# A change to a kernel

A Trainium2 kernel in raw Bass. Each change is traced through the code before it is run; then its result is given, and at the end why.

## The inputs

The reference program's inputs, by name, type and shape:

~~~text
L0_attn_data: float32 [8, 256, 512]
L0_attn_weight: float32 [512, 512]
L0_attn_mask: int32 [512, 512]
L0_ffn_W: float32 [512, 512]
L0_ffn_bias: float32 [512]
L0_ffn_A: float32 [16, 16, 512]
L0_ffn_Bf: float32 [16, 512, 16]
L0_ffn_coeffs: float32 [16]
L0_ffn_scales: float32 [16]
L1_attn_Wq_down: float32 [512, 64]
L1_attn_Wq_up: float32 [64, 512]
L1_attn_Wq_rope: float32 [512, 8192]
L1_attn_Wkv_down: float32 [512, 64]
L1_attn_Wk_up: float32 [64, 512]
L1_attn_Wv_up: float32 [64, 512]
L1_attn_Wk_rope: float32 [512, 64]
L1_attn_Wo: float32 [512, 512]
L1_ffn_w_gate_up: float32 [2752, 512]
L1_ffn_w_down: float32 [512, 1376]
~~~

## The kernel

This version passes the check below. Parts that the changes do not touch are left out, as marked.

~~~python
import concourse.bass as bass
from concourse import mybir
from contextlib import ExitStack
F32 = mybir.dt.float32
F32R = mybir.dt.float32r
I32 = mybir.dt.int32
ALU = mybir.AluOpType
ACT = mybir.ActivationFunctionType
AXX = mybir.AxisListType.X
P = 128
TOK, D = 2048, 512
NT = TOK // P
G = 4
GT = NT // G
GW = GT * P
DC = D // P
S = 256
# ... lines 18 to 20 left out
NI = -(-I_FF // P)
PW = 3 * D // 2
CW = 3 * D
L0_AT = 8 * CW
H = 128
HD, ROPE = 4, 64
# ... lines 27 to 33 left out
def split_products(nc, out, hi_w, lo_w, hi_x, lo_x, first, last):
    nc.tensor.matmul(out, hi_w, hi_x, start=first, stop=False)
    nc.tensor.matmul(out, lo_w, hi_x, start=False, stop=False)
    return nc.tensor.matmul(out, hi_w, lo_x, start=False, stop=last)
def build(nc, x, wT, mwT, maskT, a_er, b_er, coef, scal, bias, ffw, wdown, wqu, wku, wvu, wrope, wo, out):
    ctx = ExitStack()
    with ctx:
        def sem(name):
            return ctx.enter_context(nc.semaphore(name))
        def sbuf(stack, name, shape, dt):
            return stack.enter_context(nc.sbuf_tensor(name, shape, dt))
        x_mid = nc.dram_tensor("x_mid", (NT, P, D), F32).ap()
        exq = nc.dram_tensor("exq", (H, EX, TOK), F32).ap()
        exk = nc.dram_tensor("exk", (H, EX, TOK), F32).ap()
        att = nc.dram_tensor("att", (H, HD + 1, TOK), F32).ap()
        psum = ctx.enter_context(nc.psum_tensor("psum", [P, 8 * 512], F32))
        def bank(n):
            return psum[:, 512 * n:512 * n + 512]
        ident = sbuf(ctx, "ident", [P, P], F32)
        stat = sbuf(ctx, "stat", [P, GT, 6], F32)
        mv = sbuf(ctx, "mv", [P, GT, 2], F32)
        rstd = sbuf(ctx, "rstd", [P, GT], F32)
        nbias = sbuf(ctx, "nbias", [P, GT], F32)
        veps = sbuf(ctx, "veps", [P, GT], F32)
# ... lines 58 to 70 stand in the diff
        s_scal = sbuf(setup, "s_scal", [P, 2], F32)
        s_bias = sbuf(setup, "s_bias", [1, D], F32)
        s_ones = sbuf(setup, "s_ones", [1, P], F32)
        s_bd = sbuf(setup, "s_bd", [P, P], F32)
        s_cnt = sbuf(setup, "s_cnt", [P, DC * D // MB], F32)
        s_keep = sbuf(setup, "s_keep", [P, DC * D // MB], F32)
        setup.close()
        XTH = sbuf(set_a, "XTH", [P, DC, GW], F32R)
        XTL = sbuf(set_a, "XTL", [P, DC, GW], F32R)
# ... lines 80 to 111 stand in the diff
        b_uph = tuple(X2[:, n // 2, n % 2, :] for n in (1, 2, 3))
        b_upl = tuple(X2[:, n // 2, n % 2, :] for n in (4, 5, 6))
        b_cq, b_ckv = WRH[:, 1, :], WRL[:, 1, :]
        b_eh = X1[:, 0:2, :, :].rearrange("p a b n -> p (a b) n")
        b_el = X1[:, 2:4, :, :].rearrange("p a b n -> p (a b) n")
        set_b.close()
        x_loaded = [sem(f"x_loaded{g}") for g in range(G)]
        loaded = dict((n, sem("loaded_" + n)) for n in ("updates", "bias", "mask", "wT", "mw"))
        setup_done = sem("setup_done")
        wts = dict((n, sem(n)) for n in ("w_ready", "b_ready", "cnt_ready", "cnt_sum", "keep_ready", "upd_done",
                                         "weff_done", "mw_done", "wh_done", "bias_bc", "ident0", "ident_done",
                                         "consts_done"))
        def half(W, n):
            return W[:, L0_AT + n * DC * D:L0_AT + (n + 1) * DC * D]
        with nc.Block() as block:
            @block.sync
            def _(sp):
                for dst, src, signal in ((s_coef[:, :], coef, "updates"), (s_scal[:, :], scal, "updates"),
# ... lines 130 to 132 left out
                    sp.dma_start(dst, src).then_inc(loaded[signal], 16)
# ... lines 134 to 143 left out
            def _(dve):
# ... lines 145 to 150 left out
                nc.vector.tensor_tensor(s_coef[:, :], s_coef[:, :], s_scal[:, :], ALU.mult).then_inc(wts["w_ready"], 1)
                dve.wait_ge(wts["w_ready"], 1)
                for k in range(2):
                    nc.vector.tensor_scalar(s_b[:, k, :], s_b[:, k, :], s_coef[:, k:k + 1], None,
                                            ALU.mult).then_inc(wts["b_ready"], 1)
# ... lines 156 to 184 left out
            def _(pe):
# ... lines 186 to 188 left out
                for c in range(DC):
                    for k in range(2):
                        last = nc.tensor.matmul(bank(c), s_a[:, k, P * c:P * (c + 1)], s_b[:, k, :], start=(k == 0),
                                                stop=(k == 1))
                    last.then_inc(wts["upd_done"], 1)
                nc.tensor.matmul(bank(5), s_ones[:, :], s_bias[:, :], start=True, stop=True).then_inc(wts["bias_bc"], 1)
# ... lines 195 to 197 left out
        NORM = ("stat_step", "waited", "var", "rstd", "stats", "normed", "transposed", "high", "low")
        FFN = ("raw_high", "raw_read", "split", "products", "residual", "gate_up", "gated", "hidden", "hidden_high",
               "hidden_low", "down", "stored")
        def dense_sems(tag, names):
            return dict((n, sem(tag + n)) for n in names)
        def tp_bank(t):
            return bank(4 + (t + 2) % 4)
        def moments(dve, s, n, srcs):
            for t in range(GT):
                nc.vector.bn_stats(stat[:, t, :], srcs[t]).then_inc(s["stat_step"], 1)
            dve.wait_ge(s["stat_step"], n * (2 * GT) + GT)
            dve.sem_inc(s["waited"], 1)
            for t in range(GT):
                nc.vector.bn_aggr(mv[:, t, :], stat[:, t, :]).then_inc(s["stat_step"], 1)
            dve.wait_ge(s["stat_step"], n * (2 * GT) + 2 * GT)
            nc.vector.tensor_scalar(veps[:, :], mv[:, :, 1], EPS, None, ALU.add).then_inc(s["var"], 1)
        def offsets(dve, s, n):
            dve.wait_ge(s["rstd"], n + 1)
            nc.vector.scalar_tensor_tensor(out=nbias[:, :], in0=mv[:, :, 0], scalar=-1.0, in1=rstd[:, :],
                                           op0=ALU.mult, op1=ALU.mult).then_inc(s["stats"], 1)
        def inverse_root(pool, s, n):
            pool.wait_ge(s["var"], n + 1)
            if n > 0:
                pool.wait_ge(s["normed"], GT * n)
            nc.gpsimd.tensor_tensor(rstd[:, :], veps[:, :], minus_half[:, :], ALU.pow).then_inc(s["rstd"], 1)
        def normalise(act, s, n, group, t, src, dst, wait_slot):
            act.wait_ge(s["stats"], group + 1)
            if wait_slot:
                act.wait_ge(s["transposed"], n - 1)
            nc.scalar.activation(dst, src, ACT.Identity, bias=nbias[:, t:t + 1],
                                 scale=rstd[:, t:t + 1]).then_inc(s["normed"], 1)
        def transpose(pe, s, n, t, src, wait_bank):
            pe.wait_ge(s["normed"], n + 1)
            if wait_bank is not None:
                pe.wait_ge(s["low"], wait_bank)
            for c in range(DC):
                last = nc.tensor.transpose(tp_bank(t)[:, P * c:P * (c + 1)], src[:, P * c:P * (c + 1)], ident[:, :])
            last.then_inc(s["transposed"], 1)
        def chunks(ap):
            return ap.rearrange("p (c n) -> p c n", c=DC)
# ... lines 238 to 243 stand in the diff
        def xt(W, t):
            return W[:, :, P * t:P * (t + 1)]
        def xtile(T):
            return X[:, bass.ds(T, 1), :].rearrange("p a d -> p (a d)")
        def linear_pe(pe, s, m, w):
            def product(t):
                pe.wait_ge(s["low"], m + (t + 1))
                if not isinstance(m, int) or m + t >= 4:
                    pe.wait_ge(s["residual"], m + (t - 3))
                for c in range(DC):
                    wh, wl = (half(W, w)[:, D * c:D * (c + 1)] for W in (WH, WL))
                    last = split_products(nc, bank(t), XTH[:, c, P * t:P * (t + 1)], XTL[:, c, P * t:P * (t + 1)], wh,
                                          wl, c == 0, c == DC - 1)
                last.then_inc(s["products"], 1)
# ... lines 258 to 268 left out
        def linear_dve(dve, s, m, n, T, T_later, bias_at):
            dve.wait_ge(s["normed"], m + GT)
            offsets(dve, s, n + 1)
            for t in range(GT):
# ... lines 273 to 275 left out
                else:
                    residual(s, t, T, 0.5, s["acc"])
                    dve.wait_ge(s["acc"], bias_at + (t + 1))
                    nc.vector.tensor_tensor(xtile(T + t), xtile(T + t), bias_half[:, :],
                                            ALU.add).then_inc(s["residual"], 1)
                if t == 2 and T_later is not None:
                    dve.wait_ge(s["residual"], m + 1)
# ... lines 283 to 286 left out
        def residual(s, t, T, factor, signal):
            nc.vector.scalar_tensor_tensor(out=xtile(T + t), in0=bank(t), scalar=factor, in1=xtile(T + t),
                                           op0=ALU.mult, op1=ALU.add).then_inc(signal, 1)
        def gate_up(pe, s, m, g, i):
# ... lines 291 to 295 left out
            for k in range(2):
                for c in range(DC):
                    a = i * CW + k * D + c * P
                    last = split_products(nc, bank(4 + 2 * (i % 2) + k), WH[:, a:a + P], WL[:, a:a + P], XTH[:, c, :],
                                          XTL[:, c, :], c == 0, c == DC - 1)
            last.then_inc(s["gate_up"], 1)
        def down(pe, s, m, g, i, wait_banks):
# ... lines 303 to 306 left out
            for t in range(GT):
                hh, hl = (W[:, i % 2, P * t:P * (t + 1)] for W in (HH, HL))
                last = split_products(nc, bank(t), hh, hl, WH[:, a:a + D], WL[:, a:a + D], i == 0, i == NI - 1)
# ... lines 310 to 344 left out
        def ffn_dve(dve, s, m, g, ln, n, T, T_next, ahead, prior):
            for i in range(NI):
# ... lines 347 to 349 left out
                nc.vector.tensor_tensor(HF[:, :], bank(5 + 2 * (i % 2)), SG[:, :], ALU.mult).then_inc(s["hidden"], 1)
                if ahead and i == 4:
                    dve.wait_ge(s["residual"], prior)
                    moments(dve, s, n, [xtile(T_next + t) for t in range(GT)])
                if ahead and i == 5:
                    dve.wait_ge(s["normed"], ln)
# ... lines 356 to 359 left out
                nc.vector.tensor_tensor(HL[:, i % 2, :], HF[:, :], HH[:, i % 2, :],
                                        ALU.subtract).then_inc(s["hidden_low"], 1)
# ... lines 362 to 370 left out
        def load_pieces(sp, s, todo, raw_in):
            for n, (src, _, width, _) in enumerate(todo):
                if n >= 2:
                    sp.wait_ge(s["raw_read"], n - 1)
                sp.dma_start(RAW[:, n % 2, 0:width], src).then_inc(raw_in[n % 2], 16)
        def split_piece(pool, s, raw_in, n, piece):
            _, a, width, chunk = piece
            raw = RAW[:, n % 2, 0:width]
            pool.wait_ge(raw_in[n % 2], 16 * (n // 2 + 1))
            nc.gpsimd.tensor_scalar(WH[:, a:a + width], raw, 1.0, 1.0, ALU.mult, ALU.mult).then_inc(s["raw_high"], 1)
            pool.wait_ge(s["raw_high"], n + 1)
            nc.gpsimd.tensor_tensor(WL[:, a:a + width], raw, WH[:, a:a + width], ALU.subtract).then_inc(s["raw_read"], 1)
            if chunk is not None:
                pool.wait_ge(s["raw_read"], n + 1)
                pool.sem_inc(s["split"], 1)
        sa = dense_sems("a_", NORM + FFN + ("acc", "consts"))
        raw_in = [sem(f"a_raw_in{n}") for n in range(2)]
        todo = [p for i in range(NI) for p in pieces(i)]
# ... lines 389 to 403 stand in the diff
                for n in range(LG):
                    inverse_root(pool, sa, n + 1)
                    if n * CW < L0_AT:
                        for k in (2 * n, 2 * n + 1):
                            split_piece(pool, sa, raw_in, k, todo[k])
                pool.wait_ge(sa["products"], FF0)
                for k in range(2 * L0_AT // CW, len(todo)):
# ... lines 411 to 416 stand in the diff
                    transpose(pe, sa, t, t, XN[:, t % 2, :], None)
                for layer, w in enumerate(LAYERS):
                    m0 = layer * NT
                    if layer == 0:
                        linear_pe(pe, sa, 0, w)
                    with pe.Fori(int(layer == 0), G) as g:
                        linear_pe(pe, sa, g * GT + m0, w)
                with pe.Fori(0, G - 1) as g:
                    ffn_pe(pe, sa, g * GT + FF0, g, g * GT + (FF0 + GT), True)
# ... lines 426 to 434 stand in the diff
                        linear_act(act, sa, g * GT + m0, g + G * layer, (g + 1) % G * GT)
                with act.Fori(0, G - 1) as g:
                    ffn_act(act, sa, g * GT + FF0, g, g * GT + (FF0 + GT), g + (LG + 1), g * GT + GT, True)
                ffn_act(act, sa, FF0 + NT - GT, G - 1, 0, 0, 0, False)
            @block.vector
            def _(dve):
                dve.wait_ge(setup_done, 3)
                dve.wait_ge(x_loaded[0], 16)
                nc.vector.memset(minus_half[:, :], -0.5).then_inc(sa["consts"], 1)
                dve.wait_ge(sa["consts"], 1)
                moments(dve, sa, 0, [X[:, t, :] for t in range(GT)])
                offsets(dve, sa, 0)
                dve.wait_ge(x_loaded[1], 16)
                moments(dve, sa, 1, [X[:, GT + t, :] for t in range(GT)])
                for t in range(GT):
                    low_half(dve, sa, t, t, xt(XTL, t), xt(XTH, t))
                for g in range(2, G):
                    dve.wait_ge(x_loaded[g], 16)
                for layer, w in enumerate(LAYERS):
                    m0, last = layer * NT, layer == len(LAYERS) - 1
                    bias_at = None if w else (layer // 2) * NT
                    with dve.Fori(0, G - int(last)) as g:
                        linear_dve(dve, sa, g * GT + m0, g + G * layer, g * GT, (g + 2) % G * GT,
                                   None if bias_at is None else g * GT + bias_at)
                    if last:
                        linear_dve(dve, sa, m0 + NT - GT, G * layer + G - 1, NT - GT, None, bias_at + NT - GT)
# ... lines 461 to 473 stand in the diff
        def all_stored(eng):
# ... lines 475 to 506 stand in the diff
                    for r, src in rows:
                        sp.wait_ge(sp1["ex_high" if src is eh else "ex_low"], NEX * g + n + 1)
                        sp.dma_start(ex[32 * c:32 * (c + 1), HD * r:HD * (r + 1), GW * g:GW * (g + 1)],
                                     src.bitcast(F32)).then_inc(ex_stored[n % NSLOT], 16)
# ... lines 511 to 544 stand in the diff
                    if k >= NSLOT:
# ... lines 546 to 633 stand in the diff
        ex_in = [sem(f"m_ex_in{n}") for n in range(G)]
        row_in = [sem(f"m_row_in{n}") for n in range(2)]
        sums_out = [sem(f"m_sums_out{n}") for n in range(G)]
        TURN = 8
        TURNS = UNITS // TURN
        ST = (psum[:, 0:1024], psum[:, 1024:2048])
        MX = (bank(4), bank(5))
        QR = bank(6)
        AUX = bank(7)
        PVO, TR = AUX[:, 0:S], AUX[0:8, S:S + P]
# ... lines 644 to 666 left out
        def sync_step(sp, i, k):
            tg, pair = k % G, i * 2 + k // G
            if active(i, k, 0):
                if tg == 0 and more_pairs(i, k):
                    sp.wait_ge(m["wr_low"], i * 2 + (k // G + 1))
                    sp.dma_start(WRAW[:, (k // G + 1) % 2, :], wrope[bass.ds(i * 2 + (k // G + 1), 1)].rearrange(
                        "a p n -> p (a n)")).then_inc(m["wraw_loaded"], 16)
                wait_unit(sp, m["scores"], i, k, 4, 2, 2)
# ... lines 675 to 706 left out
        def split_rope(pool, i, k, w, n):
            pool.wait_ge(m["wraw_loaded"], (n + 1) * 16)
            if not isinstance(i, int) or TURN * i + k > 0:
                pool.wait_ge(m["q_ps"], count(i, k, 0, 1, 0))
            pool.sem_inc(m["waited"], 1)
            nc.gpsimd.tensor_scalar(WRH[:, w, :], WRAW[:, w, :], 1.0, 1.0, ALU.mult,
                                    ALU.mult).then_inc(m["wr_high"], 1)
            pool.wait_ge(m["wr_high"], n + 1)
            nc.gpsimd.tensor_tensor(WRL[:, w, :], WRAW[:, w, :], WRH[:, w, :], ALU.subtract).then_inc(m["wr_low"], 1)
        def pe_step(pe, i, k):
            tg, w = k % G, k // G
            def maxima(j):
# ... lines 719 to 722 left out
                for q in range(2):
                    last = nc.tensor.matmul(MX[j % 2][:, S * q:S * (q + 1)],
# ... lines 725 to 727 left out
            def queries(cs):
                for c in cs:
                    a = P * c
                    last = split_products(nc, QR, WRH[:, w, a:a + P], WRL[:, w, a:a + P],
# ... lines 732 to 754 left out
            if active(i, k, 3):
# ... lines 756 to 758 left out
                for h in range(2):
                    wait_unit(pe, m["exps"], i, k, 4, 2, h + 1)
                    for b in range(2):
                        for kt in range(2):
# ... lines 763 to 767 left out
                            last = nc.tensor.matmul(o, K2[:, ks], X2[:, t3, h, qs], start=False, stop=True)
                    last.then_inc(m["scores"], 1)
            if active(i, k, 4):
# ... lines 771 to 775 left out
                for kt in range(2):
                    for j in range(4):
                        h, b = j // 2, j % 2
                        last = nc.tensor.matmul(PVO[32 * j:32 * (j + 1), :], VST[:, GT * t4 + 2 * b + kt, h, :],
# ... lines 780 to 782 left out
        def act_step(act, i, k):
# ... lines 784 to 788 left out
            if active(i, k, 0):
# ... lines 790 to 792 left out
                nc.scalar.copy(X2[ROPE:P, tg, 0, :], QR[0:ROPE, :]).then_inc(m["q_high1"], 1)
                nc.scalar.copy(X1[0:ROPE, tg, 1, :], QR[ROPE:P, :])
                nc.scalar.copy(X2[ROPE:P, tg, 1, :], QR[ROPE:P, :]).then_inc(m["q_high"], 1)
# ... lines 796 to 801 left out
        def dve_step(dve, i, k):
# ... lines 803 to 810 left out
            if active(i, k, 0):
                wait_unit(dve, m["q_high1"], i, k, 0, 1, 1)
                nc.vector.tensor_tensor(X2[0:ROPE, tg, 0, :], QR[0:ROPE, :], X1[0:ROPE, tg, 0, :], ALU.subtract)
                wait_unit(dve, m["q_high"], i, k, 0, 1, 1)
                nc.vector.tensor_tensor(X2[0:ROPE, tg, 1, :], QR[ROPE:P, :], X2[ROPE:P, tg, 1, :],
                                        ALU.subtract).then_inc(m["q_low"], 1)
            if active(i, k, 4):
                wait_unit(dve, m["pv"], i, k, 4, 1, 1)
                wait_dma(dve, sums_out, i, k, 8, 64)
                nc.vector.tensor_copy(OSB[:, k % G, :], PVO).then_inc(m["pv_out"], 1)
        with nc.Block() as block:
            @block.sync
            def _(sp):
                sp.dma_start(WRAW[:, 0, :], wrope[0]).then_inc(m["wraw_loaded"], 16)
                project_sync(sp)
                sp.wait_ge(m["ones"], 1)
                steps(sp, sync_step)
                for n in range(G):
# ... lines 829 to 835 stand in the diff
                pool.wait_ge(m["vst_init"], 1)
                nc.gpsimd.memset(VST[:, :, :, HD:HD + 1], 1.0).then_inc(m["vst_init"], 1)
                pool.wait_ge(m["vst_init"], 2)
                pool.wait_ge(sp1["v_copied"], NT)
# ... lines 840 to 846 stand in the diff
            def _(act):
                project_act(act)
                all_stored(act)
                steps(act, act_step)
            @block.tensor
            def _(pe):
# ... lines 853 to 859 stand in the diff
        craw_in = [sem(f"c_raw_in{n}") for n in range(2)]
        wo_cols = [(0, PW), (PW, 2 * PW), (2 * PW, DC * D)]
        ctodo = [(wo[:, a:b], L0_AT + a, b - a, None) for a, b in wo_cols]
        NWO = len(ctodo)
        ctodo += [p for i in range(NI) for p in pieces(i)]
        NUM = (XN[:, 0, :], XN[:, 1, :], SG[:, :])
        DEN = (bias_half[:, :], HF[:, :])
        o = dict((n, sem("o_" + n)) for n in ("zeros", "spread", "recip", "factor", "quotient"))
        num_in = [sem(f"o_num_in{n}") for n in range(3)]
        den_in = [sem(f"o_den_in{n}") for n in range(2)]
        def ot(W, Z, g):
            return Z[:, :, :] if g % 2 == 0 else half(W, 1).rearrange("p (c n) -> p c n", c=DC)
        with nc.Block() as block:
            @block.sync
            def _(sp):
                load_pieces(sp, sc, ctodo, craw_in)
                for g in range(G):
                    sp.wait_ge(sc["residual"], NT + GT * (g + 1))
                    sp.dma_start(out[GT * g:GT * (g + 1)].rearrange("t p d -> p t d"),
                                 X[:, GT * g:GT * (g + 1), :]).then_inc(sc["stored"], 16)
                sp.wait_ge(sc["stored"], 16 * G)
            @block.gpsimd
            def _(pool):
                nc.gpsimd.memset(spread[:, :, :], 0.0).then_inc(o["zeros"], 1)
                pool.wait_ge(o["zeros"], 1)
                for c in range(DC):
                    v = spread[:, c, :].rearrange("p (h d) -> p h d", d=HD)
                    nc.gpsimd.affine_select(out=v, in_=v, compare_op=ALU.not_equal, fill=1.0, base=-c * P // HD,
                                            pattern=[[-1, P // HD], [0, HD]],
                                            channel_multiplier=1).then_inc(o["spread"], 1)
                for k, piece in enumerate(ctodo):
                    if k == NWO + 12:
                        inverse_root(pool, sc, 0)
                    if k == NWO + 2 * L0_AT // CW:
                        pool.wait_ge(sc["products"], NT)
# ... lines 895 to 898 left out
            def _(pe):
# ... lines 900 to 909 left out
                for g in range(G):
                    if g + 1 < G:
                        factors(g + 1)
                    for t in range(GT):
                        if g > 0:
                            pe.wait_ge(sc["residual"], GT * (g - 1) + t + 1)
                        for c in range(DC):
                            if t == 0:
                                pe.wait_ge(sc["low"], DC * g + c + 1)
                                if g == 0:
                                    pe.wait_ge(sc["raw_read"], -(-D * (c + 1) // PW))
                            wh, wl = (half(W, 0)[:, D * c:D * (c + 1)] for W in (WH, WL))
                            last = split_products(nc, bank(t), ot(WH, XTH, g)[:, c, P * t:P * (t + 1)],
                                                  ot(WL, XTL, g)[:, c, P * t:P * (t + 1)], wh, wl, c == 0,
                                                  c == DC - 1)
                        last.then_inc(sc["products"], 1)
# ... lines 926 to 931 left out
            def _(act):
                def load_den(g):
                    if g >= 2:
                        act.wait_ge(o["factor"], DC * (g - 1))
                    act.dma_start(DEN[g % 2], att[:, HD, GW * g:GW * (g + 1)]).then_inc(den_in[g % 2], 16)
                def load_num(n):
                    g, c = n // DC, n % DC
                    if n >= 3:
                        act.wait_ge(sc["low"], n - 2)
                    act.dma_start(NUM[n % 3], att[32 * c:32 * (c + 1), 0:HD, GW * g:GW * (g + 1)]
# ... lines 942 to 946 left out
                for g in range(G):
                    act.dma_start(X[:, GT * g:GT * (g + 1), :], x_mid[GT * g:GT * (g + 1)].rearrange("t p d -> p t d")
                                  ).then_inc(sc["loaded"], 16)
                for n in range(G * DC):
                    g, c = n // DC, n % DC
                    if c == 0 and 1 <= g < G - 1:
                        load_den(g + 1)
                    act.wait_ge(o["quotient"], n + 1)
                    if g >= 2:
                        act.wait_ge(sc["products"], GT * (g - 1))
# ... lines 957 to 965 stand in the diff
            @block.vector
            def _(dve):
                def invert(g):
                    dve.wait_ge(den_in[g % 2], 16 * (g // 2 + 1))
                    nc.vector.reciprocal(DEN[g % 2], DEN[g % 2]).then_inc(o["recip"], 1)
                def add_projection(g, t):
                    dve.wait_ge(sc["products"], GT * g + t + 1)
                    residual(sc, t, GT * g, 1.0, sc["residual"])
                def divide(n):
                    dve.wait_ge(o["factor"], n + 1)
                    dve.wait_ge(num_in[n % 3], 16 * (n // 3 + 1))
                    nc.vector.tensor_tensor(NUM[n % 3], NUM[n % 3], bank(4 + n % DC),
                                            ALU.mult).then_inc(o["quotient"], 1)
                def quotient_low(n):
                    g, c = n // DC, n % DC
                    dve.wait_ge(sc["high"], n + 1)
                    if g >= 2:
                        dve.wait_ge(sc["products"], GT * (g - 1))
                    nc.vector.tensor_tensor(ot(WL, XTL, g)[:, c, :], NUM[n % 3], ot(WH, XTH, g)[:, c, :],
                                            ALU.subtract).then_inc(sc["low"], 1)
                invert(0)
                divide(0)
                for n in range(G * DC):
# ... lines 989 to 994 left out
                    if n == DC:
                        dve.wait_ge(sc["loaded"], 16 * G)
# ... lines 997 to 1000 left out
                dve.wait_ge(sc["residual"], GT)
# ... lines 1002 to 1017 left out
    data = a["L0_attn_data"]
# ... lines 1019 to 1058 left out
~~~

## The check

Each version is built for the chip and then run in the instruction-level simulator with its race detector on. The run must end, and the outputs must be finite and agree with the reference within bounds. A version can fail by a data race, a semaphore race, a deadlock, NaN or inf, wrong values, a read of memory that it has not written, or a refusal by the build. The simulator fills memory that was never written with NaN and refuses most reads of bytes that still belong to an earlier tile. The race detector takes semaphore waits and drains, with what follows from them, as order. Queue order serves between TensorE's matmuls and transposes, except in the row-tile case below; on another engine it does not order a compute instruction's write after an earlier compute instruction's read, whatever the distance. It also counts as data races, when nothing orders them, two engines on one PSUM bank and 32-partition quadrant, reads included; two matmuls from different row tiles of one tiling mode into one bank and quadrant; and two Pool instructions in which different Q7 cores both read or both write the same 16 partitions, the cores being counted from each operand's start partition. A wait on an engine's compute instruction covers its earlier compute instructions. Most reads of SBUF or PSUM bytes last written under another tensor's name are refused, padding included.

## Change 1, to the kernel above

~~~diff
--- before.py
+++ after.py
@@ -58,13 +58,17 @@
         minus_half = sbuf(ctx, "minus_half", [P, GT], F32)
         set_a = ExitStack()
         X = sbuf(set_a, "X", [P, NT, D], F32)
+        bias_half = sbuf(set_a, "bias_half", [P, D], F32)
+        setup = ExitStack()
+        s_mask = sbuf(setup, "s_mask", [P, DC * D], I32)
+        setup.close()
+        RAW = sbuf(set_a, "RAW", [P, 2, CW // 2], F32)
+        spread = sbuf(set_a, "spread", [P, DC, P], F32)
         WH = sbuf(set_a, "WH", [P, NI * CW], F32R)
         WL = sbuf(set_a, "WL", [P, NI * CW], F32R)
-        bias_half = sbuf(set_a, "bias_half", [P, D], F32)
         setup = ExitStack()
         s_wT = sbuf(setup, "s_wT", [P, DC * D], F32)
         s_mw = sbuf(setup, "s_mw", [P, DC * D], F32)
-        s_mask = sbuf(setup, "s_mask", [P, DC * D], I32)
         s_a = sbuf(setup, "s_a", [P, 2, D], F32)
         s_b = sbuf(setup, "s_b", [P, 2, D], F32)
         s_coef = sbuf(setup, "s_coef", [P, 2], F32)
@@ -80,32 +84,30 @@
         HH = sbuf(set_a, "HH", [P, 2, GW], F32R)
         HL = sbuf(set_a, "HL", [P, 2, GW], F32R)
         XN = sbuf(set_a, "XN", [P, 2, D], F32)
-        RAW = sbuf(set_a, "RAW", [P, 2, CW // 2], F32)
-        spread = sbuf(set_a, "spread", [P, DC, P], F32)
         SG = sbuf(set_a, "SG", [P, GW], F32)
         HF = sbuf(set_a, "HF", [P, GW], F32)
         set_a.close()
         set_b = ExitStack()
+        PB = sbuf(set_b, "PB", [P, 2, 4 * 512], F32)
+        X1 = sbuf(set_b, "X1", [P, G, 2, GW], F32R)
+        VST = sbuf(set_b, "VST", [P, NT, 2, 32], F32)
+        WUP = sbuf(set_b, "WUP", [P, 2, D], F32)
+        OSB = sbuf(set_b, "OSB", [P, G, S], F32)
         XAH = sbuf(set_b, "XAH", [P, DC, TOK], F32R)
         XAL = sbuf(set_b, "XAL", [P, DC, TOK], F32R)
         K1 = sbuf(set_b, "K1", [P, 2, TOK], F32R)
         K2 = sbuf(set_b, "K2", [P, TOK], F32R)
-        X1 = sbuf(set_b, "X1", [P, G, 2, GW], F32R)
         X2 = sbuf(set_b, "X2", [P, G, 2, GW], F32R)
         WRH = sbuf(set_b, "WRH", [P, 2, DC * P], F32R)
         WRL = sbuf(set_b, "WRL", [P, 2, DC * P], F32R)
         NM = sbuf(set_b, "NM", [8, 2, P], F32R)
-        PB = sbuf(set_b, "PB", [P, 2, 4 * 512], F32)
         WRAW = sbuf(set_b, "WRAW", [P, 2, DC * P], F32)
-        VST = sbuf(set_b, "VST", [P, NT, 2, 32], F32)
         VA = sbuf(set_b, "VA", [P, NT, D], F32)
-        OSB = sbuf(set_b, "OSB", [P, G, S], F32)
-        WUP = sbuf(set_b, "WUP", [P, 2, D], F32)
         MXS = sbuf(set_b, "MXS", [P, 2, 8], F32)
         b_xn = sbuf(set_b, "b_xn", [P, 2, D], F32)
         b_wdh = sbuf(set_b, "b_wdh", [P, DC, 2 * P], F32R)
         b_wdl = sbuf(set_b, "b_wdl", [P, DC, 2 * P], F32R)
-        b_x = PB[:, :, :].rearrange("p a (t d) -> p a t d", t=GT)
+        b_x = X[:, 0:2 * GT, :].rearrange("p (a t) d -> p a t d", t=GT)
         b_wd = VST[:, :, :, :].rearrange("p a b c -> p (a b c)")
         b_kt = X2[:, 0, 0, :]
         b_up = (WUP[:, 0, :], WUP[:, 1, :], OSB[:, 0:2, :].rearrange("p a b -> p (a b)"))
@@ -238,6 +240,12 @@
         def high_half(act, s, n, t, dst):
             act.wait_ge(s["transposed"], n + 1)
             nc.scalar.copy(dst, chunks(tp_bank(t))).then_inc(s["high"], 1)
+        def first_group(act, s):
+            normalise(act, s, 0, 0, 0, X[:, 0, :], XN[:, 0, :], False)
+            for t in range(GT):
+                if t + 1 < GT:
+                    normalise(act, s, t + 1, 0, t + 1, X[:, t + 1, :], XN[:, (t + 1) % 2, :], t + 1 >= 2)
+                high_half(act, s, t, t, xt(XTH, t))
         def low_half(dve, s, m, t, dst, high):
             dve.wait_ge(s["high"], m + 1)
             nc.vector.tensor_tensor(dst, chunks(tp_bank(t)), high, ALU.subtract).then_inc(s["low"], 1)
@@ -389,15 +397,25 @@
         LAYERS = (0, 1, 0)
         FF0 = len(LAYERS) * NT
         LG = len(LAYERS) * G
+        sb = dense_sems("b_", NORM)
+        sp1 = dict((n, sem("p_" + n)) for n in (
+            "w_loaded", "wd_high", "wd_low", "up_high", "up_low", "c_ps", "k_ps", "c_high", "c_low", "k_high", "k_low",
+            "k_again", "ex_ps", "ex_high", "ex_low", "v_copied"))
+        x_in = [sem(f"x_in{n}") for n in range(2)]
+        ex_stored = [sem(f"ex_stored{n}") for n in range(4)]
         with nc.Block() as block:
             @block.sync
             def _(sp):
                 load_pieces(sp, sa, todo, raw_in)
+                sp.wait_ge(sa["raw_read"], len(todo))
+                sp.wait_ge(sa["residual"], FF0)
+                for dst, src in [(b_wd, wdown)] + [(b_up[n][r:r + ROPE, :], w) for n, w in enumerate((wqu, wku, wvu))
+                                                   for r in (0, ROPE)]:
+                    sp.dma_start(dst, src).then_inc(sp1["w_loaded"], 16)
                 for g in range(G):
                     sp.wait_ge(sa["residual"], FF0 + GT * (g + 1))
                     sp.dma_start(x_mid[GT * g:GT * (g + 1)].rearrange("t p d -> p t d"),
                                  X[:, GT * g:GT * (g + 1), :]).then_inc(sa["stored"], 16)
-                sp.wait_ge(sa["stored"], 16 * G)
             @block.gpsimd
             def _(pool):
                 inverse_root(pool, sa, 0)
@@ -411,6 +429,8 @@
                     split_piece(pool, sa, raw_in, k, todo[k])
                 for n in range(LG + 1, LG + G):
                     inverse_root(pool, sa, n)
+                pool.wait_ge(sa["normed"], FF0 + NT)
+                inverse_root(pool, sb, 0)
             @block.tensor
             def _(pe):
                 for t in range(GT):
@@ -426,9 +446,7 @@
                 ffn_pe(pe, sa, FF0 + NT - GT, G - 1, 0, False)
             @block.scalar
             def _(act):
-                for t in range(GT):
-                    normalise(act, sa, t, 0, t, X[:, t, :], XN[:, t % 2, :], t >= 2)
-                    high_half(act, sa, t, t, xt(XTH, t))
+                first_group(act, sa)
                 for layer, w in enumerate(LAYERS):
                     m0 = layer * NT
                     with act.Fori(0, G) as g:
@@ -461,13 +479,11 @@
                 with dve.Fori(0, G - 1) as g:
                     ffn_dve(dve, sa, g * GT + FF0, g, g * GT + (FF0 + GT), g + (LG + 1), g * GT, g * GT + GT, True,
                             g * GT + (FF0 + 2 * GT - NT))
+                dve.wait_ge(sa["residual"], FF0 + GT)
+                moments(dve, sb, 0, [X[:, t, :] for t in range(GT)])
+                dve.wait_ge(sa["normed"], FF0 + NT)
+                offsets(dve, sb, 0)
                 ffn_dve(dve, sa, FF0 + NT - GT, G - 1, 0, 0, NT - GT, 0, False, 0)
-        sb = dense_sems("b_", NORM)
-        sp1 = dict((n, sem("p_" + n)) for n in (
-            "w_loaded", "wd_high", "wd_low", "up_high", "up_low", "c_ps", "k_ps", "c_high", "c_low", "k_high", "k_low",
-            "k_again", "ex_ps", "ex_high", "ex_low", "v_copied"))
-        x_in = [sem(f"x_in{n}") for n in range(2)]
-        ex_stored = [sem(f"ex_stored{n}") for n in range(4)]
         NEX = 2 * DC
         NOUT = NEX + GT
         NSLOT = 4
@@ -475,32 +491,31 @@
             for n in range(NSLOT):
                 eng.wait_ge(ex_stored[n], 16 * 3 * NEX * G // NSLOT)
         def ex_bank(n):
-            return bank((2 + n) % 4)
-        def k_again(pool, g):
-            at = slice(GW * g, GW * (g + 1))
-            pool.wait_ge(sp1["k_high"], g + 1)
-            nc.gpsimd.tensor_scalar(K1[0:ROPE, 1, at], K1[0:ROPE, 0, at], 1.0, 1.0, ALU.mult,
-                                    ALU.mult).then_inc(sp1["k_again"], 1)
+            return bank(n % 4)
+        C_PS, K_PS = bank(6), bank(7)
+        def tile_bank(n):
+            return 2 + n % 2
         def project_pool(pool):
+            pool.wait_ge(sp1["w_loaded"], 16 * 7)
+            for n in range(3):
+                nc.gpsimd.tensor_scalar(b_uph[n], b_up[n], 1.0, 1.0, ALU.mult, ALU.mult).then_inc(sp1["up_high"], 1)
+            inverse_root(pool, sb, 1)
+            split_rope(pool, 0, 0, 0, 0)
+            nc.gpsimd.memset(K1[ROPE:96, :, :].bitcast(F32), 1.0).then_inc(m["ones"], 1)
             for g in range(G):
-                inverse_root(pool, sb, g)
-                if g > 0:
-                    k_again(pool, g - 1)
-            k_again(pool, G - 1)
+                if g + 2 < G:
+                    inverse_root(pool, sb, g + 2)
+                at = slice(GW * g, GW * (g + 1))
+                pool.wait_ge(sp1["k_high"], g + 1)
+                nc.gpsimd.tensor_scalar(K1[0:ROPE, 1, at], K1[0:ROPE, 0, at], 1.0, 1.0, ALU.mult,
+                                        ALU.mult).then_inc(sp1["k_again"], 1)
         def project_sync(sp):
-            def load_x(g):
-                if g >= 2:
-                    sp.wait_ge(sb["normed"], GT * (g - 1))
+            sp.wait_ge(sa["stored"], 16 * G)
+            for g in range(2, G):
+                sp.wait_ge(sb["normed"], GT * (g - 1))
                 sp.dma_start(b_x[:, g % 2, :, :], x_mid[GT * g:GT * (g + 1)].rearrange("t p d -> p t d")
                              ).then_inc(x_in[g % 2], 16)
-            load_x(0)
-            for dst, src in [(b_wd, wdown)] + [(b_up[n][r:r + ROPE, :], w) for n, w in enumerate((wqu, wku, wvu))
-                                               for r in (0, ROPE)]:
-                sp.dma_start(dst, src).then_inc(sp1["w_loaded"], 16)
-            load_x(1)
             for g in range(G):
-                if g + 2 < G:
-                    load_x(g + 2)
                 for n in range(NEX):
                     c, eh, el = n % DC, b_eh[:, n % NSLOT, :], b_el[:, n % NSLOT, :]
                     ex, rows = (exq, ((0, eh), (1, eh), (2, el))) if n < DC else (exk, ((0, eh), (2, eh), (1, el)))
@@ -511,34 +526,47 @@
             all_stored(sp)
         def project_dve(dve):
             def x_moments(g):
-                dve.wait_ge(x_in[g % 2], 16 * (g // 2 + 1))
+                if g >= 2:
+                    dve.wait_ge(x_in[g % 2], 16)
                 moments(dve, sb, g, [b_x[:, g % 2, t, :] for t in range(GT)])
+            def x_offsets(g):
+                dve.wait_ge(sb["normed"], GT * g)
+                offsets(dve, sb, g)
             def x_low(n):
-                low_half(dve, sb, n, n % GT, XAL[:, :, P * n:P * (n + 1)], XAH[:, :, P * n:P * (n + 1)])
-            x_moments(0)
-            offsets(dve, sb, 0)
+                low_half(dve, sb, n, tile_bank(n), XAL[:, :, P * n:P * (n + 1)], XAH[:, :, P * n:P * (n + 1)])
+            def cq_low(g):
+                dve.wait_ge(sp1["c_high"], 2 * g + 1)
+                nc.vector.tensor_tensor(b_cq[ROPE:P, :], C_PS[0:ROPE, :], b_cq[0:ROPE, :],
+                                        ALU.subtract).then_inc(sp1["c_low"], 1)
+            def ckv_low(g):
+                dve.wait_ge(sp1["c_high"], 2 * g + 2)
+                nc.vector.tensor_tensor(b_ckv[0:ROPE, :], C_PS[ROPE:P, :], b_ckv[ROPE:P, :],
+                                        ALU.subtract).then_inc(sp1["c_low"], 1)
+            def k_low(g):
+                dve.wait_ge(sp1["k_high"], g + 1)
+                nc.vector.tensor_tensor(K2[ROPE:P, GW * g:GW * (g + 1)], K_PS[ROPE:P, :], b_kt[ROPE:P, :],
+                                        ALU.subtract).then_inc(sp1["k_low"], 1)
+            x_moments(1)
             dve.wait_ge(sp1["wd_high"], 1)
             nc.vector.tensor_tensor(b_wdl[:, :, :], b_wd.rearrange("p (c n) -> p c n", c=DC), b_wdh[:, :, :],
                                     ALU.subtract).then_inc(sp1["wd_low"], 1)
+            for n in range(GT):
+                x_low(n)
+            x_offsets(1)
             for n in range(3):
                 dve.wait_ge(sp1["up_high"], n + 1)
                 nc.vector.tensor_tensor(b_upl[n], b_up[n], b_uph[n], ALU.subtract).then_inc(sp1["up_low"], 1)
-            x_moments(1)
-            for n in range(GT):
-                x_low(n)
+            x_low(GT)
+            cq_low(0)
+            x_low(GT + 1)
+            ckv_low(0)
+            x_low(GT + 2)
+            x_low(GT + 3)
+            k_low(0)
+            x_moments(2)
+            x_offsets(2)
             for g in range(G):
-                dve.wait_ge(sp1["c_high"], 2 * g + 1)
-                nc.vector.tensor_tensor(b_cq[ROPE:P, :], bank(0)[0:ROPE, :], b_cq[0:ROPE, :],
-                                        ALU.subtract).then_inc(sp1["c_low"], 1)
-                dve.wait_ge(sp1["c_high"], 2 * g + 2)
-                nc.vector.tensor_tensor(b_ckv[0:ROPE, :], bank(0)[ROPE:P, :], b_ckv[ROPE:P, :],
-                                        ALU.subtract).then_inc(sp1["c_low"], 1)
-                dve.wait_ge(sp1["k_high"], g + 1)
-                nc.vector.tensor_tensor(K2[ROPE:P, GW * g:GW * (g + 1)], bank(1)[ROPE:P, :], b_kt[ROPE:P, :],
-                                        ALU.subtract).then_inc(sp1["k_low"], 1)
-                if g + 1 < G:
-                    dve.wait_ge(sb["normed"], GT * (g + 1))
-                    offsets(dve, sb, g + 1)
+                n2 = GT * (g + 2)
                 for n in range(NEX):
                     k = NEX * g + n
                     dve.wait_ge(sp1["ex_high"], k + 1)
@@ -546,88 +574,145 @@
                         dve.wait_ge(ex_stored[n % NSLOT], 48 * (k // NSLOT))
                     nc.vector.tensor_tensor(b_el[:, n % NSLOT, :], ex_bank(n), b_eh[:, n % NSLOT, :],
                                             ALU.subtract).then_inc(sp1["ex_low"], 1)
-                    if n % 2 and g + 1 < G:
-                        x_low(GT * (g + 1) + n // 2)
+                    if n % 2 == 0 and n > 0 and g + 2 < G:
+                        x_low(n2 + n // 2 - 1)
                 if g + 2 < G:
-                    x_moments(g + 2)
+                    x_low(n2 + GT - 1)
+                if g + 3 < G:
+                    x_moments(g + 3)
+                if g + 1 < G:
+                    cq_low(g + 1)
+                    if g + 3 < G:
+                        x_offsets(g + 3)
+                    ckv_low(g + 1)
+                    k_low(g + 1)
         def project_act(act):
             def x_normalise(n):
                 normalise(act, sb, n, n // GT, n % GT, b_x[:, n // GT % 2, n % GT, :], b_xn[:, n % 2, :], n >= 2)
             def x_high(n):
-                high_half(act, sb, n, n % GT, XAH[:, :, P * n:P * (n + 1)])
-            act.wait_ge(sp1["w_loaded"], 16 * 7)
-            nc.scalar.copy(b_wdh[:, :, :], b_wd.rearrange("p (c n) -> p c n", c=DC)).then_inc(sp1["wd_high"], 1)
-            for n in range(GT):
-                x_normalise(n)
-                x_high(n)
-            for n in range(3):
-                nc.scalar.copy(b_uph[n], b_up[n]).then_inc(sp1["up_high"], 1)
-            for g in range(G):
-                at = slice(GW * g, GW * (g + 1))
+                high_half(act, sb, n, tile_bank(n), XAH[:, :, P * n:P * (n + 1)])
+            def cq_high(g):
                 act.wait_ge(sp1["c_ps"], g + 1)
                 if g > 0:
+                    act.wait_ge(sp1["ex_ps"], NOUT * (g - 1) + DC)
+                nc.scalar.copy(b_cq[0:ROPE, :], C_PS[0:ROPE, :]).then_inc(sp1["c_high"], 1)
+            def ckv_high(g):
+                if g > 0:
                     act.wait_ge(sp1["ex_ps"], NOUT * g)
-                nc.scalar.copy(b_cq[0:ROPE, :], bank(0)[0:ROPE, :]).then_inc(sp1["c_high"], 1)
-                nc.scalar.copy(b_ckv[ROPE:P, :], bank(0)[ROPE:P, :]).then_inc(sp1["c_high"], 1)
+                nc.scalar.copy(b_ckv[ROPE:P, :], C_PS[ROPE:P, :]).then_inc(sp1["c_high"], 1)
+            def k_high(g):
+                at = slice(GW * g, GW * (g + 1))
                 act.wait_ge(sp1["k_ps"], g + 1)
                 if g > 0:
                     act.wait_ge(sp1["k_low"], g)
-                nc.scalar.copy(b_kt[ROPE:P, :], bank(1)[ROPE:P, :])
-                nc.scalar.copy(K2[0:ROPE, at], bank(1)[0:ROPE, :])
-                nc.scalar.copy(K1[0:ROPE, 0, at], bank(1)[0:ROPE, :]).then_inc(sp1["k_high"], 1)
+                nc.scalar.copy(b_kt[ROPE:P, :], K_PS[ROPE:P, :])
+                nc.scalar.copy(K2[0:ROPE, at], K_PS[0:ROPE, :])
+                nc.scalar.copy(K1[0:ROPE, 0, at], K_PS[0:ROPE, :]).then_inc(sp1["k_high"], 1)
+            x_normalise(0)
+            x_normalise(1)
+            act.wait_ge(sp1["w_loaded"], 16 * 7)
+            nc.scalar.copy(b_wdh[:, :, :], b_wd.rearrange("p (c n) -> p c n", c=DC)).then_inc(sp1["wd_high"], 1)
+            x_high(0)
+            x_normalise(2)
+            x_high(1)
+            x_normalise(3)
+            x_high(2)
+            x_high(3)
+            x_normalise(GT)
+            x_normalise(GT + 1)
+            x_high(GT)
+            x_normalise(GT + 2)
+            cq_high(0)
+            x_high(GT + 1)
+            ckv_high(0)
+            x_normalise(GT + 3)
+            x_high(GT + 2)
+            x_high(GT + 3)
+            k_high(0)
+            act.wait_ge(sa["stored"], 16 * G)
+            for g in range(G):
+                n2 = GT * (g + 2)
+                if g + 2 < G:
+                    x_normalise(n2)
                 for n in range(NEX):
                     k = NEX * g + n
                     act.wait_ge(sp1["ex_ps"], NOUT * g + n + 1)
                     if k >= NSLOT:
                         act.wait_ge(ex_stored[n % NSLOT], 48 * (k // NSLOT))
                     nc.scalar.copy(b_eh[:, n % NSLOT, :], ex_bank(n)).then_inc(sp1["ex_high"], 1)
-                    if g + 1 < G:
-                        if n % 2:
-                            x_high(GT * (g + 1) + n // 2)
-                        else:
-                            x_normalise(GT * (g + 1) + n // 2)
+                    if g + 2 < G:
+                        if n % 2 and n + 1 < NEX:
+                            x_normalise(n2 + (n + 1) // 2)
+                        elif n % 2 == 0 and n > 0:
+                            x_high(n2 + n // 2 - 1)
+                if g + 2 < G:
+                    x_high(n2 + GT - 1)
+                if g + 1 < G:
+                    cq_high(g + 1)
                 for t in range(GT):
                     act.wait_ge(sp1["ex_ps"], NOUT * g + NEX + t + 1)
                     nc.scalar.copy(VA[:, GT * g + t, :], ex_bank(NEX + t)).then_inc(sp1["v_copied"], 1)
+                if g + 1 < G:
+                    ckv_high(g + 1)
+                    k_high(g + 1)
         def project_pe(pe):
             def x_transpose(n):
-                transpose(pe, sb, n, n % GT, b_xn[:, n % 2, :], n - 3 if n >= GT else None)
-            for n in range(GT):
-                x_transpose(n)
-            for g in range(G):
-                at = slice(GW * g, GW * (g + 1))
+                transpose(pe, sb, n, tile_bank(n), b_xn[:, n % 2, :], n - 1 if n >= 2 else None)
+            def project_down(g, k, ps, signal):
+                for c in range(DC):
+                    at = slice(GW * g, GW * (g + 1))
+                    last = split_products(nc, ps, b_wdh[:, c, P * k:P * (k + 1)], b_wdl[:, c, P * k:P * (k + 1)],
+                                          XAH[:, c, at], XAL[:, c, at], c == 0, c == DC - 1)
+                last.then_inc(signal, 1)
+            def c_down(g):
                 pe.wait_ge(sb["low"], GT * (g + 1))
                 pe.wait_ge(sp1["wd_low"], 1)
                 if g > 0:
-                    pe.wait_ge(sp1["v_copied"], GT * g)
-                for k, signal in ((0, "c_ps"), (1, "k_ps")):
-                    for c in range(DC):
-                        last = split_products(nc, bank(k), b_wdh[:, c, P * k:P * (k + 1)],
-                                              b_wdl[:, c, P * k:P * (k + 1)], XAH[:, c, at], XAL[:, c, at],
-                                              c == 0, c == DC - 1)
-                    last.then_inc(sp1[signal], 1)
-                pe.wait_ge(sp1["up_low"], 3)
-                for n in range(NOUT):
-                    if n == 0:
-                        pe.wait_ge(sp1["c_low"], 2 * g + 1)
-                    if n == 2:
-                        pe.wait_ge(sp1["c_low"], 2 * g + 2)
-                        pe.wait_ge(sp1["k_low"], g + 1)
-                    if n >= NSLOT:
-                        pe.wait_ge(sp1["ex_low"], NEX * g + n - NSLOT + 1)
-                    elif g > 0 and n < 2:
-                        pe.wait_ge(sp1["v_copied"], GT * (g - 1) + n + 1)
-                    part, c = n // DC, n % DC
-                    both = b_ckv if part else b_cq
-                    for up in (b_uph, b_upl):
-                        if part < 2:
-                            w, r = up[part][:, P * c:P * (c + 1)], both
-                        else:
-                            w, r = both[:, P * c:P * (c + 1)], up[part]
-                        last = nc.tensor.matmul(ex_bank(n), w, r, start=up is b_uph, stop=up is b_upl)
-                    last.then_inc(sp1["ex_ps"], 1)
-                    if n % 2 and n < NEX and g + 1 < G:
-                        x_transpose(GT * (g + 1) + n // 2)
+                    pe.wait_ge(sp1["c_low"], 2 * g)
+                project_down(g, 0, C_PS, sp1["c_ps"])
+            def k_down(g):
+                if g > 0:
+                    pe.wait_ge(sp1["k_low"], g)
+                project_down(g, 1, K_PS, sp1["k_ps"])
+            def up(g, n):
+                part, c = n // DC, n % DC
+                if c == 0 and part < 2:
+                    pe.wait_ge(sp1["c_low"], 2 * g + part + 1)
+                if n >= NSLOT:
+                    pe.wait_ge(sp1["ex_low"], NEX * g + n - NSLOT + 1)
+                elif g > 0:
+                    pe.wait_ge(sp1["v_copied"], GT * (g - 1) + n + 1)
+                both = b_ckv if part else b_cq
+                for up_w in (b_uph, b_upl):
+                    if part < 2:
+                        w, r = up_w[part][:, P * c:P * (c + 1)], both
+                    else:
+                        w, r = both[:, P * c:P * (c + 1)], up_w[part]
+                    last = nc.tensor.matmul(ex_bank(n), w, r, start=up_w is b_uph, stop=up_w is b_upl)
+                last.then_inc(sp1["ex_ps"], 1)
+            for n in range(GT):
+                x_transpose(n)
+            c_down(0)
+            x_transpose(GT)
+            x_transpose(GT + 1)
+            k_down(0)
+            x_transpose(GT + 2)
+            x_transpose(GT + 3)
+            pe.wait_ge(sp1["up_low"], 3)
+            for g in range(G):
+                n2 = GT * (g + 2)
+                for n in range(NEX):
+                    up(g, n)
+                    if n % 2 == 0 and n > 0 and g + 2 < G:
+                        x_transpose(n2 + n // 2 - 1)
+                if g + 2 < G:
+                    x_transpose(n2 + GT - 1)
+                if g + 1 < G:
+                    c_down(g + 1)
+                for n in range(NEX, NOUT):
+                    up(g, n)
+                if g + 1 < G:
+                    k_down(g + 1)
         m = dict((n, sem("m_" + n)) for n in (
             "ones", "vst_init", "wraw_loaded", "wr_high", "wr_low", "q_ps", "q_high1", "q_high", "q_low", "mx_ps", "maxed", "max_t",
             "neg_max", "waited", "scores", "exps", "vst", "pv", "pv_out"))
@@ -829,7 +914,6 @@
                     sp.wait_ge(sums_out[n], 64 * UNITS // G)
             @block.gpsimd
             def _(pool):
-                split_rope(pool, 0, 0, 0, 0)
                 project_pool(pool)
                 pool.wait_ge(sp1["wd_low"], 1)
                 nc.gpsimd.memset(VST[:, :, :, :], 0.0).then_inc(m["vst_init"], 1)
@@ -840,7 +924,6 @@
                 steps(pool, pool_step)
             @block.vector
             def _(dve):
-                nc.vector.memset(K1[ROPE:96, :, :].bitcast(F32), 1.0).then_inc(m["ones"], 1)
                 project_dve(dve)
                 steps(dve, dve_step)
             @block.scalar
@@ -853,7 +936,7 @@
                 project_pe(pe)
                 pe.wait_ge(sp1["v_copied"], NT)
                 pe.wait_ge(sp1["ex_low"], NEX * G)
-                pe.wait_ge(sb["low"], NT)
+                pe.wait_ge(sp1["k_low"], G)
                 pe.wait_ge(sp1["k_again"], G)
                 steps(pe, pe_step)
         sc = dense_sems("c_", NORM + FFN + ("loaded",))
@@ -957,9 +1040,7 @@
                     nc.scalar.copy(ot(WH, XTH, g)[:, c, :], NUM[n % 3]).then_inc(sc["high"], 1)
                     if 1 <= n and n + 2 < G * DC:
                         load_num(n + 2)
-                for t in range(GT):
-                    normalise(act, sc, t, 0, t, X[:, t, :], XN[:, t % 2, :], t >= 2)
-                    high_half(act, sc, t, t, xt(XTH, t))
+                first_group(act, sc)
                 with act.Fori(0, G - 1) as g:
                     ffn_act(act, sc, g * GT + NT, g, g * GT + GT, g + 1, g * GT + GT, True)
                 ffn_act(act, sc, 2 * NT - GT, G - 1, 0, 0, 0, False)
~~~

### Trace

1. Hunks in order.
- Allocation: `bias_half`, `s_mask`, `RAW` and `spread` move ahead of `WH`; `PB`, `X1`, `VST`, `WUP`, `OSB` move to the front of `set_b`; `b_x` becomes `X[:, 0:8]`.
- `first_group`: normalise runs one tile ahead of `high_half`.
- Block A sync: seven weight DMAs (`w_loaded`) move in; the closing `stored` wait goes.
- Block A Pool and DVE: statistics of `sb` group 0.
- Projection banks: `ex_bank` = n % 4, `C_PS` 6, `K_PS` 7, `tile_bank`.
- `project_pool` takes the `b_uph` copies, `split_rope` and the `K1[ROPE:96]` memset, formerly on DVE.
- `project_sync`, `project_dve`, `project_act`, `project_pe` are reordered; `x_in` loads only groups 2 and 3.
- One of the PE waits before the steps changes from `sb["low"]` to `k_low`; block C uses `first_group`.

2. Layout in bytes per partition from the start of the sets, allocated in order.
- `set_a`: `X` 0–32768, `bias_half` –34816, `RAW` –40960, `spread` –43008, then `WH`. `s_mask` (8192) covers exactly `RAW` plus `spread`.
- `set_b`: `PB` 0–16384, `X1` –32768, `VST` –36864, `WUP` –40960, `OSB` –45056.
- Each set holds the same tensors as before, so neither total grows.

3. Do the early weight loads hit live bytes? `b_wd` (`VST`) covers `bias_half` and the start of `RAW`. `WUP` covers the rest of `RAW`. `OSB[:, 0:2]` is 40960–43008, which is `spread` and stops short of `WH`. `sp.wait_ge(sa["raw_read"], len(todo))` follows the last `RAW` read. `sp.wait_ge(sa["residual"], 48)` follows the last `bias_half` add of layer 2. `spread` is first touched in block C, by its memset. These two waits close it.

4. The removed `stored` wait leaves the `x_mid` stores reading `X` into block B. `X1` lies over tiles 8–15. Its first writer, the `b_eh` copy, follows `act.wait_ge(sa["stored"], 16 * G)`, and `b_el` follows `ex_high`. The reload of tiles 0–3 and 4–7 follows `sp.wait_ge(sa["stored"], 64)` and `normed` ≥ 4 and ≥ 8. Each `x_in` semaphore now gets one DMA, matching the wait for 16. `b_x` is written and read under the name `X`. The writers of `PB` stand in left-out lines.

5. Group 0 statistics in block A. `moments(dve, sb, 0)` reads tiles 0–3 after `residual` ≥ 52. The `sa["normed"]` total is 4 + 12·4 + 3·4 = 64 = `FF0 + NT`, so both new waits name the final count. Pool writes `rstd`, and DVE writes `nbias`, only after that count. The new `mv` write comes after the last `sa` `offsets` read by the wait on `stat_step` inside `moments`, which covers the earlier DVE compute.

6. `first_group`: normalise n writes `XN[:, n % 2]` and, for n ≥ 2, waits `transposed` ≥ n − 1, which is the transpose of tile n − 2. For t = 0..3 the banks are 6, 7, 4, 5, all distinct. Nothing waits in a circle: normalise 2 needs transpose 0 only.

7. PSUM in the projection. `tp_bank(tile_bank(n))` is bank 4 + n % 2. Transpose n waits `low` ≥ n − 1, the DVE read of tile n − 2. On bank 6, `cq_low` reads partitions 0–63 after `c_high` 2g+1 while `ckv_high` reads 64–127, other quadrants. `c_down(g)` waits `c_low` ≥ 2g, and `k_down(g)` waits `k_low` ≥ g. `up(g, n)` for n < 4 waits the V copy from bank n; for n = 8..11 it waits `ex_low` 8g+5..8g+8, the reads of outputs 4..7. `b_cq` is rewritten after `ex_ps` ≥ 12(g−1)+4, and `b_ckv` after `ex_ps` ≥ 12g. Before the steps, `c_down(3)` has already waited `low` ≥ 16, so the dropped wait is not missed.

8. Progress. `x_normalise(4)` needs `stats` 2: `x_offsets(1)` needs `rstd` 2, which needs `var` 2 and `normed` 4, both reached earlier. `x_normalise(8)` needs `x_offsets(2)`, issued before the DVE loop, with Pool's `inverse_root(2)` needing `normed` 8. `x_offsets(3)` needs `rstd` 4; Pool reaches it after `k_high` 1, given `var` 4 and `normed` 12, which act produces in g = 0 at n = 5. `mv` is rewritten by `x_moments(2)` after `x_low(4)`, whose `high` wait follows `stats` 2. No cycle turns up.

9. The Pool queue in block B, with start partitions:
- three `b_uph` copies, start 0, 128 partitions;
- `inverse_root(pool, sb, 1)`, start 0;
- `split_rope`: `WRH` write, `wait_ge(wr_high, 1)`, then `tensor_tensor(WRL[:, 0, :], ...)`, start 0, 128 partitions;
- `nc.gpsimd.memset(K1[ROPE:96, :, :].bitcast(F32), 1.0)`, start 64, 32 partitions;
- `inverse_root(pool, sb, 2)`, writing `rstd` on 128 partitions.

The instructions that start at 0 map core k to partitions 16k..16k+15, so among themselves no two cores share partitions. Does the memset fit that map? Counted from its start partition, cores 0 and 1 write partitions 64–79 and 80–95. The `WRL` subtract writes those same partitions with cores 4 and 5. The check counts two Pool instructions in which different cores write the same 16 partitions as a data race.

10. Is there an order between the two? The subtract increments `wr_low`, but no wait stands between it and the memset; the last Pool wait, `wr_high` ≥ 1, covers the `WRH` write and the Pool instructions before it, not the subtract. The Trainium skill, "GPSIMD Engine Reference", states that consecutive Pool instructions are no barrier between Q7 cores: each core starts the next instruction when its own share is done. For a read of what a different core wrote it asks for a wait on the producer's completion semaphore. The other side is open too. `inverse_root(2)` waits `var` 3 and `normed` 8, neither of which follows from `m["ones"]`; the printed waiter of `ones` is sync, after `project_sync`. Its `rstd` write uses cores 4 and 5 on partitions 64–95 as well. Both pairs are unordered on every schedule.

11. Remaining operands. The Pool copies into float32r `b_uph` read and write SBUF only. `m` is defined before `project_pool` is called. `ones` still gets one increment. The `w_loaded` waits name the full 7·16 = 112.

12. Weighing. is followed by this: Layout, names and banks close on printed lines, apart from the left-out lines noted in step 4; the counts of step 5 rest on left-out lines too. The one fault shown is the memset moved to Pool at start partition 64, unordered against the `WRL` write before it and the `rstd` write after it. The forecast is a data race reported early in block B, first at the `WRL` subtract and the `K1` memset.

Verdict before the run: it fails with a data race (chance of passing: 12 in 100).

### Result

The version failed with a data race.

~~~text
RaceCondition: Serialization hazard (Pool instruction with Q7 core 4 writing SBUF partitions 64-79 then Pool instruction with Q7 core 0 writing SBUF partitions 64-79): the earlier instruction is Pool instruction #75 and engine Pool is only synchronized with Pool instructions through #74 when the current instruction issues; two Q7 cores both reading, or both writing, the same 16 SBUF partitions at the same time can corrupt data and hang the Pool engine (seen on trn2 hardware). Make the Pool engine wait for the earlier instruction's completion before it issues the current one.
Earlier instruction:
I-3772 :  PL TensorTensor wait:S[m_wr_high]>=1 out=[dt.float32r@WRL_set:[[1024, 128], [1, 512]]] in=[dt.float32@WRAW_set:[[1024, 128], [1, 512]], dt.float32r@WRH_set:[[1024, 128], [1, 512]]] op=AluOpType.subtract  update:S[m_wr_low]++1
Current instruction:
I-3773 :  PL Memset out=[dt.float32@K1_set+262144:[[4096, 32], [1, 4096]]] mode=Const constant=1065353216  update:S[m_ones]++1
~~~

## Trying a fix

Steps 9 and 10 found this fault. Pool #75 is the `K1[ROPE:96]` memset, whose core 0 writes partitions 64-79; #74 is the `WRL` subtract, whose core 4 writes them. The memset needs a wait on `wr_low` before it and one on `ones` before the `rstd` write.

~~~diff
--- before.py
+++ after.py
@@ -502,5 +502,7 @@
             inverse_root(pool, sb, 1)
             split_rope(pool, 0, 0, 0, 0)
+            pool.wait_ge(m["wr_low"], 1)
             nc.gpsimd.memset(K1[ROPE:96, :, :].bitcast(F32), 1.0).then_inc(m["ones"], 1)
+            pool.wait_ge(m["ones"], 1)
             for g in range(G):
                 if g + 2 < G:
~~~

The first wait covers the `WRL` subtract and everything before it; the second covers the memset before the next Pool write. Both counts come from instructions already issued on Pool, so no circle forms, and later increments of `wr_low` follow the wait. The remaining printed Pool operands in block B start at partition 0. Layout and counts do not change. The remaining risk is a second fault in the large reordering, perhaps in left-out lines of the steps or `ffn_dve`. Chance of passing: 85 in 100.

The patched version passed the check.

The run confirms that the two waits clear the reported race in the simulator; the patched version was not run on a chip. The cause says "Pool #75 is the `K1[ROPE:96]` memset" and "#74 is the `WRL` subtract"; in the message #75 is the subtract, and #74 is the last one synchronized. The patch cures the fault and gives up overlap of Q7 cores around the memset. No run tested either wait alone.

## Why change 1 failed

The rule comes from the check: two Pool instructions in which different Q7 cores both read or both write the same 16 partitions, counted from each operand's start partition, need an order by a wait or an explicit drain between them, although `WRL` and `K1` share no bytes. In the kernel before the change the memset ran on DVE, so no such Pool pair existed.

The message says the overlap can corrupt data and hang Pool on trn2.

The trace in hindsight. The forecast was right. Steps 9 and 10 decided it, and they hold.

The second pair of step 10, memset against the `rstd` write of `inverse_root(pool, sb, 2)`, was never reported, since the run stopped earlier. The patched version closes it with the `ones` wait.

Step 4 rested on left-out lines (`PB` writers). The patched version differs from the failing one only by the two Pool waits, so that doubt, the layout of steps 2 and 3 and the progress argument of step 8 are settled for the simulator.

To carry over. When an instruction is moved onto Pool, or to another place in its queue, count Q7 cores from the start partition of each operand and compare with the earlier and later Pool instructions that no wait or drain orders against it. Where different cores both read or both write the same 16 partitions, the later instruction must be ordered by a wait or an explicit drain after the earlier one's completion, even if the tensors differ.
